# A change to a kernel

A Trainium2 kernel in raw Bass. Each change is traced through the code before it is run; then its result is given, and at the end why.

## The inputs

From the reference program:

~~~python
kernel_name = 'mk_gnn_ffn_d1_gnn_r8_0ffe34'
~~~

The reference program's inputs, by name, type and shape:

~~~text
x: float32 [6250, 256]
src: int32 [100000]
dst: int32 [100000]
L0_gnn_W: float32 [256, 256]
L0_gnn_att_src: float32 [8, 32]
L0_gnn_att_dst: float32 [8, 32]
L0_gnn_bias: float32 [256]
L0_gnn_ln_scale: float32 [256]
L0_gnn_ln_bias: float32 [256]
L0_ffn_W_gat: float32 [256, 16]
L0_ffn_att_src: float32 [4, 4]
L0_ffn_att_dst: float32 [4, 4]
L0_ffn_b_gat: float32 [16]
L0_ffn_ln_gamma: float32 [16]
L0_ffn_ln_beta: float32 [16]
L0_ffn_W1: float32 [4, 256, 512]
L0_ffn_b1: float32 [4, 512]
L0_ffn_W2: float32 [4, 512, 256]
L0_ffn_b2: float32 [4, 256]
L0_ffn_edge_index: int32 [2, 131072]
~~~

## The kernel

This version passes the check below. Parts that the changes do not touch are left out, as marked.

~~~python
import concourse.bass as bass
from concourse import mybir
from contextlib import ExitStack
N = 6250
T = 49
NP = T * 128
D = 256
BLK = 128
CH = 4
NSL = 4
CG = 8
RUN = 7
RING = 6
HB = 512
HC = 344
HW = HC + 50
LAST = N - 1 - 48 * 128
ONE = 2.0 ** 124 * 1024 / 1052
SPREAD = 16.0
PRE2 = 8
LATE = 3
class Tick:
    def __init__(self, sem):
        self.sem, self.n = sem, 0
    def one(self):
        self.n += 1
        return self.sem, 1
    def now(self):
        return self.sem, self.n
class Graph:
    pass
def build(nc, x_d, src_d, dst_d, W_d, as_d, ad_d, bias_d, lns_d, lnb_d, Wg_d, gas_d, gad_d, bg_d, gam_d, bet_d,
# ... lines 33 to 35 left out
    ALU = mybir.AluOpType
    ACT = mybir.ActivationFunctionType
    X = mybir.AxisListType.X
    ctx = ExitStack()
    with ctx:
        def sb(name, shape, dt=f32):
            return ctx.enter_context(nc.sbuf_tensor(name, shape, dt))
        def pb(name, shape, dt=f32):
            return ctx.enter_context(nc.psum_tensor(name, shape, dt))
        def sem(name):
            return ctx.enter_context(nc.semaphore(name))
        def sems(names):
            return [sem(n) for n in names.split()]
# ... lines 49 to 52 left out
        for q in (g1, g2):
# ... lines 54 to 61 left out
            q.table = nc.dram_tensor(f"table{q.n}", (NP, q.P), f32).ap()
            q.asrc = nc.dram_tensor(f"asrc{q.n}", (NP, q.H), f32).ap()
            q.tm_d = nc.dram_tensor(f"tm{q.n}", (2 * q.K * 128,), i16).ap()
# ... lines 65 to 77 left out
        def runs_of(i):
            return range(0 if i == 0 else (CG * i - 1) // RUN + 1, (CG * i + CG - 1) // RUN + 1)
        ROUNDS = NC2 // W2
# ... lines 81 to 85 left out
        Y_d = nc.dram_tensor("Y", (25, 4, 128, 2 * D), f32).ap()
# ... lines 87 to 89 left out
        acc1 = big[:, :].rearrange("p (t r) -> p t r", r=g1.R)
# ... lines 91 to 93 left out
        early = sb("early", [128, 4608])
# ... lines 95 to 106 left out
        b1c = sb("b1c", [128, 4, 4])
        iota = sb("iota", [128, 128])
        ident = sb("ident", [128, 128])
        ident16 = sb("ident16", [128, 128], b16)
        tri = sb("tri", [128, 128])
        ones = sb("ones", [128, 128])
        pidx = sb("pidx", [128, 9])
        rmask = sb("rmask", [128, 1])
        epsc = sb("epsc", [128, 1])
        iota16 = sb("iota16", [128, 1136], f16)
        cnt, tot, pre, nch, dd, off = (sb(n, [128, T]) for n in ("cnt", "tot", "pre", "nch", "dd", "off"))
        junk = sb("junk", [128, 2 * T])
        nchi = sb("nchi", [128, T], i32)
        tcn = sb("tcn", [128, 9])
        t128 = sb("t128", [128, 9])
        small = sb("small", [128, 32])
        small4 = sb("small4", [128, 4 * T])
        mv1 = sb("mv1", [128, T, 2])
        rs1 = sb("rs1", [128, T])
# ... lines 126 to 133 left out
        DR = Sall[:, 2048:3072].bitcast(f16).rearrange("p (s n) -> p s n", s=2)
# ... lines 135 to 144 left out
        dlT_d = nc.dram_tensor("dlT1", (NC1, 128), f16).ap()
        bst = Sall[:, 392:392 + 6 * T].rearrange("p (t w) -> p t w", w=6)
        tab3 = g2.dl[:, 0:600].bitcast(b16).rearrange("p (t w h) -> p t w h", w=3, h=8)
        rest3 = Sall[:, 0:400].rearrange("p (t h) -> p t h", h=8)
        ad2 = big[:, T * g1.R:T * g1.R + 128].rearrange("p (c h) -> p c h", h=8)
        sums2 = [asall[:, :, :].rearrange("p t h -> p (t h)")[:, 160 * n:160 * n + 160].rearrange("p (c r) -> p c r", r=20)
                 for n in range(2)]
        zb = sb("zb", [128, NSL, CH, 8])[:, :, :, :]
        zc = sb("zc", [128, NSL, CH, 8])[:, :, :, :]
        rec1 = Sall[:, 0:392].rearrange("p (t h) -> p t h", h=8)
        me, mr, mx = (early[:, 768 * n:768 * n + 768].rearrange("p (s d) -> p s d", s=3) for n in range(3))
        mx3 = early[:, 2304:2816].rearrange("p (s d) -> p s d", s=2)
        hrow2 = early[:, 2816:3328].rearrange("p (s t r) -> p s t r", s=2, t=8)
        bias3, lnb3 = early[:, 4400:4528].bitcast(b16), early[:, 3632:3760].bitcast(b16)
        b3rest, b3part, b3row = Gb[:, 0, 0, 0:256], Gb[:, 1, 0, 0:128].bitcast(b16), Gb[:, 2, 0, 0:128].bitcast(b16)
        ones16 = sb("ones16", [128, 128], b16)
        pbank = [pb(f"pb{i}", [128, 512]) for i in range(8)]
        sbank = [pbank[2], pbank[3], pbank[4]]
        z1b, z1c = (z.rearrange("p s c h -> p (s c h)").rearrange("p (s c h) -> p s c h", s=2, c=CG) for z in (zb, zc))
        def tmp(i, dt, n=1024):
            ap = big[:, i * 1024:i * 1024 + n]
            return ap.bitcast(dt) if dt != f32 else ap
        def xtmp(i, dt, n=1024):
            ap = x_f[:, i * 1024:i * 1024 + n]
            return ap.bitcast(dt) if dt != f32 else ap
# ... lines 170 to 177 left out
        FIRST = 4
        xgroups = [(0, FIRST), (FIRST, 10), (10, 20), (20, 34), (34, T)]
        XEND = [hi - 1 for _, hi in xgroups]
        def stats_by(i):
            return min(FIRST + 2 * (i + 1), i + 20, T)
        XDONE = [min(i for i in range(T) if stats_by(i) >= hi) for _, hi in xgroups]
        NB = 8
# ... lines 185 to 200 left out
        CT = [x_f[:, 7680 + 64 * n:7744 + 64 * n].bitcast(f16) for n in range(2)]
# ... lines 202 to 213 left out
        def turn_at(k):
            return 5 * k + 2
        def column(j):
            return j // HB * HB + j % 16 * (HB // 16) + j % HB // 16
        def hot_at(g):
            return 5 * (g // 4) + g % 4 + 3
# ... lines 220 to 229 left out
        dlT2_d = nc.dram_tensor("dlT2", (K2 * 128, 128), f16).ap()
# ... lines 231 to 236 left out
        NYB = len(Yb)
# ... lines 238 to 244 left out
        NW, NY = len(whole), len(whole) + len(pieces) // 4
        def Y_at(n, ei):
            k = n % NY
            z = whole[k][:, 512 * ei:512 * ei + 512] if k < NW else pieces[4 * (k - NW) + ei]
            return z.rearrange("p (t d) -> p t d", t=2)
        def wait_y(e, n):
            k = n % NY
            e.wait_ge(l_y2[k], (16 if k < NW else 64) * (n // NY + 1) + y_base[k])
# ... lines 253 to 270 left out
        def outs(n):
            return min(8 * (n + 1 - len([k for k in pe_pairs if k <= n])), 4 * (T - len(pe_tiles)))
        def wait_read(e, n):
            if n in pe_pairs:
                e.wait_ge(p_dn, len(downs) + pe_tiles.index((n, 1)) + 1)
            else:
                e.wait_ge(v_out, outs(n))
        l_e1, l_e2, l_w, p_tm, s_map1, s_map2, p_hot = sems("l_e1 l_e2 l_w p_tm s_map1 s_map2 p_hot")
        l_h = sems("l_h0 l_h1 l_h2 l_h3")
        s_c, s_v, s_stage, s_cnt, p_tot, s_flag, s_fold = sems("s_c s_v s_stage s_cnt p_tot s_flag s_fold")
# ... lines 281 to 294 left out
        s_xz, v_mid, a_mid, p_mid, g_mid, s_g, s_b3 = sems("s_xz v_mid a_mid p_mid g_mid s_g s_b3")
# ... lines 296 to 311 left out
        left_d = nc.dram_tensor("left2", (128, J2), i16).ap()
# ... lines 313 to 350 left out
        LATE_FOLD = 48
        LEFT_AT = next(n for n, ops in enumerate(sort_slots) if ("left",) in ops) // CG
        def sort_at(n):
            return sort_slots[n] if n < len(sort_slots) else []
        def ffn_order():
            def up(bi):
                for f in range(4):
                    if groups[blk[bi][1]][1] == 4:
                        yield [("up", bi, f, 0)]
                        yield [("up", bi, f, 1)]
                    else:
                        yield [("up", bi, f, 0), ("up", bi, f, 1)]
            def down(bi):
                for j in range(groups[blk[bi][1]][1]):
                    yield [("down", bi, j)]
# ... lines 366 to 377 left out
        def ffn_at(n):
            return [op for s in ffn_steps[taken[n]:taken[n + 1]] for op in s] if n >= 0 else []
# ... lines 380 to 411 left out
        def sp_rows2(sp, m, n, base):
            r = n - 2 * base
            if r >= 2:
                sp.wait_ge(m["v_st"], r - 1)
            sp.dma_start(DR2[:, n % 2, :], dlT2_d[8 * n:8 * n + 8, :].rearrange("c n -> (c n)").partition_broadcast(128)).then_inc(
                m["l_dr"][n % 2], 16)
# ... lines 418 to 430 left out
        def sp_runs(sp, buf, ap, done):
            for lo, hi in ((0, 96), (96, FULL1)):
                sp.dma_start(buf[lo:hi, :], ap[lo * 896:hi * 896].rearrange("(p j) -> p j", j=896)).then_inc(done, 16)
            sp.dma_start(buf[FULL1:FULL1 + 1, 0:g1.E - 896 * FULL1], ap[896 * FULL1:g1.E].rearrange("(p j) -> p j", p=1)).then_inc(done, 16)
        def sp_far_peaks(sp):
            reg = sp.alloc_register("sp_farp")
            sp.wait_ge(s_flag, 2)
            sp.load([reg], flags[0:1, 1:2])
            with sp.If_ne(reg, 0):
                sp.wait_ge(s_farp, 1)
                sp_runs(sp, farD, dst_d, l_farp)
                sp_runs(sp, farS, src_d, l_farp)
            sp.free_register(reg)
        def sp_far(sp):
            reg = sp.alloc_register("sp_far")
            sp.load([reg], flags[0:1, 0:1])
            with sp.If_ne(reg, 0):
                sp.wait_ge(s_far, 1)
                sp_runs(sp, lastD, dst_d, l_far)
                sp_runs(sp, lastS, src_d, l_far)
                sp.dma_start(x_sb, g1.table.rearrange("(t p) r -> p t r", p=128)[:, :, 0:D]).then_inc(l_far, 16)
                sp.wait_ge(s_far, 2)
            sp.free_register(reg)
# ... lines 454 to 537 left out
            def yload(n):
                k = 1 if n == 24 else 2
                if n >= NY:
                    wait_read(sp, n - NY)
                if n % NY < NW:
                    sp.dma_start(whole[n % NY].rearrange("p (e c) -> p e c", e=4)[:, :, 0:k * D],
                                 Y_d[n, :, :, 0:k * D].rearrange("e p c -> p e c")).then_inc(l_y2[n % NY], 16)
                else:
                    for ei in range(4):
                        sp.dma_start(pieces[4 * (n % NY - NW) + ei][:, 0:k * D], Y_d[n, ei, :, 0:k * D]).then_inc(l_y2[n % NY], 16)
# ... lines 548 to 564 left out
        def sp_true_peaks(sp, q, flagged, ready):
            reg = sp.alloc_register(f"sp_peak{q.n}")
            sp.wait_ge(s_flag, flagged)
            sp.load([reg], flags[0:1, q.n:q.n + 1])
            with sp.If_ne(reg, 0):
                sp.wait_ge(s_ready, ready)
                sp.dma_start(q.asrc.rearrange("(t p) h -> p t h", p=128), asall[:, :, 0:q.H]).then_inc(l_ta[q.n - 1], 16)
            sp.free_register(reg)
# ... lines 573 to 597 left out
                        g.wait_ge(m["p_sm"], W2 * (r - 4) + 7 + k)
                    g.indirect_dma_start(out=Gt2[s][:, k, :], out_offset=None, in_=g2.table,
                                         in_offset=bass.IndirectOffsetOnAxis(ap=g2.idx[:, c:c + 1], axis=0)).then_inc(m["l_g"][s], 16)
        def pool_program(g):
            imp = dict(allow_small_or_imprecise_dtypes=True)
            g.iota(iota[:, :], [[1, 128]], base=0, channel_multiplier=0, **imp).then_inc(s_c, 1)
            g.iota(pidx[:, :], [[128, 9]], base=0, channel_multiplier=1, **imp).then_inc(s_c, 1)
            g.iota(iota16[:, :], [[1, 1136]], base=0, channel_multiplier=0, **imp).then_inc(s_c, 1)
            g.memset(ones[:, :], 1.0).then_inc(s_c, 1)
            g.memset(epsc[:, :], 1e-5).then_inc(s_c, 1)
            g.memset(ones16[:, :], 1.0).then_inc(s_c, 1)
            g.wait_ge(s_c, 6)
            for out, op in ((ident, ALU.is_equal), (tri, ALU.is_gt), (ident16, ALU.is_equal)):
                g.affine_select(out=out[:, :], in_=ones[:, :], compare_op=op, fill=0.0, base=0, pattern=[[1, 128]],
                                channel_multiplier=-1).then_inc(s_c, 1)
            g.affine_select(out=rmask[:, :], in_=ones[:, 0:1], compare_op=ALU.is_gt, fill=0.0, base=N - 48 * 128,
                            pattern=[[0, 1]], channel_multiplier=-1).then_inc(s_c, 1)
            gb = Tick(s_b3)
            g.wait_ge(l_w, 16 * 10)
            for out, row in ((bias3, biasB), (lnb3, lnbB)):
                rest = row
                for n in range(3):
                    g.tensor_copy(b3part, rest).then_inc(*gb.one())
                    g.wait_ge(*gb.now())
                    g.tensor_scalar(out if n == 0 else b3row, b3part, ident[:, n:n + 1], None, ALU.mult).then_inc(*gb.one())
                    if n < 2:
                        g.tensor_tensor(b3rest, rest, b3part, ALU.subtract).then_inc(*gb.one())
                    g.wait_ge(*gb.now())
                    if n:
                        g.tensor_tensor(out, out, b3row, ALU.add).then_inc(*gb.one())
                        g.wait_ge(*gb.now())
                    rest = b3rest
            g.wait_ge(s_map, 3)
            for k in range(4):
                g.wait_ge(l_h[k], 16 * (13 if k == 0 else 12))
            for i in range(NG1):
                for k in range(CG):
                    c = i * CG + k
                    if i >= 4 and k % 2 == 0:
                        g.wait_ge(p_sum, (i - 4) * CG + k + 2)
                    g.indirect_dma_start(out=G1[i % 4][:, k, :], out_offset=None, in_=g1.table,
                                         in_offset=bass.IndirectOffsetOnAxis(ap=g1.idx[:, c:c + 1], axis=0)).then_inc(l_g[i % 4], 16)
            gc = Tick(s_g)
            g.wait_ge(s_xz, 2)
            for kind, n in mid_g:
                if kind == "n":
                    uh = acc1[:, n, 0:256].rearrange("p (h c) -> p h c", c=32)
                    g.tensor_tensor(uh, uh, rec1[:, n, :].unsqueeze(2).broadcast_to([128, 8, 32]), ALU.mult).then_inc(g_mid, 1)
                    continue
                mv, rs, last = (mv2, rs2, "ag") if kind == "p2" else (mv3, rs3, "g3")
                o = slice(GL[n], GE[n] + 1)
                t, h = ((junk[:, o], off[:, o]) if kind == "p2" else (junk[:, T + GL[n]:T + GE[n] + 1], dd[:, o]))
                g.wait_ge(v_mid, v_at[(last, GE[n])])
                g.tensor_scalar(t, mv[:, o, 1], 1e-5, None, ALU.add).then_inc(*gc.one())
                g.wait_ge(*gc.now())
# ... lines 653 to 655 left out
                for step in range(3):
# ... lines 657 to 665 left out
                    else:
                        g.tensor_tensor(rs[:, o], rs[:, o], t, ALU.mult).then_inc(g_mid, 1)
                if kind == "p3":
                    g.tensor_scalar(t, mv[:, o, 0], -1.0, None, ALU.mult).then_inc(*gc.one())
                    g.wait_ge(*gc.now())
                    g.tensor_tensor(nb3[:, o], t, rs[:, o], ALU.mult).then_inc(g_mid, 1)
            g.wait_ge(l_h[0], 16 * 17)
            g.wait_ge(l_h[1], 16 * 15)
            g_edges2(g, main2, 0, ROUNDS, 0)
        def a_features(a, q, i, m, rs, nb):
            if i < T:
                if m >= 2:
                    a.wait_ge(p_tr, m - 1)
                a.activation(xn[:, i % 2, :], x_sb[:, i, :], ACT.Identity, scale=rs[:, i:i + 1], bias=nb[:, i:i + 1]).then_inc(a_xn, 1)
            if 0 <= i - 3 < T:
                m3 = m - 3
                a.wait_ge(p_ft, m3 + 1)
                if m3 >= 4:
                    a.wait_ge(l_h[m3 % 4], 16 * (m3 // 4))
                a.copy(asall[:, m3, 0:8], pbank[2 + m3 % 3][:, 256:264])
                a.copy(hrow[m3 % 4], pbank[2 + m3 % 3][:, 0:q.R]).then_inc(a_hc, 1)
        def a_sort(a, op):
            if op[0] == "turn":
                k = op[1]
                a.wait_ge(p_hot, turn_at(k))
                a.copy(CT[k % 2], hot_bank[:, 0:128]).then_inc(a_av, 1)
            if op[0] == "hot":
                g = op[1]
                a.wait_ge(p_hot, hot_at(g))
                if g >= 4:
                    a.wait_ge(p_pl, 4 * (g - 3))
                a.activation(Av[g % 4], hot_bank[:, :], ACT.Relu).then_inc(a_av, 1)
        def a_ffn(a, op):
            if op[0] == "up" and op[3] == 1:
                _, bi, f, _ = op
                ei, gi = blk[bi]
                n, nt, b = 4 * bi + f, groups[gi][1], 5 + (4 * bi + f) % 2
                a.wait_ge(p_up, n + 1)
                if bi >= 2:
                    a.wait_ge(p_dn, last_down[bi - 2] + 1)
                a.activation(hh[:, bi % 2, f, 0:nt * 128], pbank[b][:, 0:nt * 128], ACT.Gelu,
                             bias=b1c[:, ei, f:f + 1]).then_inc(a_gel, 1)
# ... lines 708 to 710 left out
            def tables(i, u):
                r = i - base
                a.load(regs[u * CH:u * CH + CH], g2.tm[0:1, i * W2 + u * CH:i * W2 + u * CH + CH])
                if u == 0 and r >= 2:
                    a.wait_ge(m["p_ad"], 4 * (r - 2) + 4)
                for k in range(u * CH, u * CH + CH):
                    t = a.copy(tabw[:, i % 2, 24 * k:24 * k + 24],
                               tab3f[:, bass.ds(a.snap(regs[k], min_val=0, max_val=T * 24), 24)])
                t.then_inc(m["a_tw"], 1)
# ... lines 720 to 762 left out
        def scalar_program(a):
            a.wait_ge(s_c, 10)
            def deviations(k):
                lo, hi = xgroups[k]
                a.wait_ge(s_mv, k + 1)
                a.activation(rs1[:, lo:hi], mv1[:, lo:hi, 1], ACT.Sqrt, bias=epsc[:, :]).then_inc(a_rs, 1)
            a.activation(rs1[:, 0:1], epsc[:, :], ACT.Sqrt).then_inc(a_rs, 1)
            a.wait_ge(a_rs, 1)
            deviations(0)
# ... lines 772 to 787 left out
            def first_halves(i):
                for n in runs_of(i):
                    a.load([reg], g1.tm[0:1, 128 * K1 + n:128 * K1 + n + 1])
                    if n >= RING:
                        a.wait_ge(p_ad, (RUN * (n - RING) + RUN - 1) // CG + 1)
                    o = a.snap(reg, min_val=0, max_val=(T - 1) * 48)
                    a.activation(tabr[n % RING], tab31f[:, bass.ds(o, 48)], ACT.Copy, scale=maskA[:, n:n + 1]).then_inc(a_tabA, 1)
                    a.activation(tabs[n % RING], tab31f[:, bass.ds(o + 48, 48)], ACT.Copy, scale=maskB[:, n:n + 1]).then_inc(a_tabA, 1)
# ... lines 796 to 798 left out
            for i in range(NG1 + 1):
# ... lines 800 to 805 left out
                for k in range(CG):
                    if k == 3 and i >= 1:
                        a.wait_ge(v_z, 4 * e + 4)
                        a.activation(G1[e % 4][:, :, 256:264], z1b[:, e % 2, :, :], ACT.Exp).then_inc(a_ex, 1)
                    if k == 4 and i + 1 < NG1:
                        first_halves(i + 1)
# ... lines 812 to 818 left out
                       pbank[5 + k // 4][0:rows, 128 * (k % 4):128 * (k % 4 + kn)]).then_inc(a_d2, 1)
            for kind, i in mid_a:
                u, g = acc1[:, i, 0:256], i
                if kind == "a1":
                    a.wait_ge(l_x2[i // 12], 32)
                    if i >= 3:
                        a.wait_ge(p_mid, p_at[("A", i - 3)])
                    a.activation(mx[:, i % 3, :], x_sb[:, i, :], ACT.Identity, scale=rs1[:, i:i + 1], bias=nb1[:, i:i + 1]).then_inc(a_mid, 1)
                if kind == "e":
                    a.wait_ge(v_mid, v_at[("u", i)])
                    a.activation(me[:, i % 3, :], u, ACT.Exp).then_inc(a_mid, 1)
                if kind == "r":
                    a.wait_ge(v_mid, v_at[("u", i)])
                    a.activation(mr[:, i % 3, :], u, ACT.Relu).then_inc(a_mid, 1)
                if kind == "f1":
                    if group_of(i) < LASTG:
                        a.wait_ge(g_mid, g_at[("p3", group_of(i))])
                    else:
                        a.wait_ge(v_mid, v_at[("p3", LASTG)])
                    if i >= 2:
                        a.wait_ge(p_mid, p_at[("tr", i - 2)])
                    a.activation(mx3[:, i % 2, :], x_sb[:, i, :], ACT.Identity, scale=rs3[:, i:i + 1], bias=nb3[:, i:i + 1]).then_inc(a_mid, 1)
                if kind == "xt":
                    a.wait_ge(p_mid, p_at[("tr", i)])
                    a.copy(xT[:, i, 0:256], pbank[i % 2][:, 0:256]).then_inc(a_mid, 1)
                if kind == "hc":
                    a.wait_ge(p_mid, p_at[("ft", GE[g])])
                    if g >= 2:
                        a.wait_ge(l_h[g % 2], 16 * (13 - g % 2 + g // 2))
                    a.copy(hrow2[:, g % 2, 0:GE[g] - GL[g] + 1, 0:20], mid_F(g)[:, :, 0:20]).then_inc(a_mid, 1)
            a.wait_ge(s_self, 1)
            a.activation(acc2[:, 0:T, 16:20], small4[:, :].rearrange("p (t h) -> p t h", h=4), ACT.Exp).then_inc(a_self, 1)
            a.wait_ge(s_self, 2)
            a.activation(zl, zl, ACT.Exp).then_inc(a_self, 1)
            a.wait_ge(s_start2, 1)
            a.wait_ge(l_h[0], 16 * 17)
# ... lines 855 to 864 left out
            a.wait_ge(s_sc, 2)
            a.activation(late_ct, late_ct, ACT.Sqrt, scale=1.0 / 16, bias=epsc[:, :]).then_inc(a_sc, 1)
            a.wait_ge(s_sc, 3)
            a.activation(late_r1, late_r1, ACT.Exp).then_inc(a_sc, 1)
            a.wait_ge(s_sc, 4)
            for kind, q in out_a:
# ... lines 871 to 890 left out
        GE = [7, 15, 23, 31, 39, 45, 48]
        LASTG = len(GE) - 1
        GL = [0] + [e + 1 for e in GE[:-1]]
        def group_of(i):
            return next(g for g, e in enumerate(GE) if i <= e)
        def mid_order():
            vo, ao, po, go = [], [], [], []
            ready2, ready3, l_next, t_next, f_next, x_next, b_next = -1, -1, 0, 0, 0, 0, 0
            late, late2, late3 = [], [], []
            for k in range(200):
                row = [[], [], []]
                for i in range(0 if k == 0 else k + 9, min(k + 10, T)):
                    go.append(("n", i))
                if k < T:
                    row[0] = [("u", k)]
                if 0 <= k - 2 < T:
                    row[1] = [("s", k - 2), ("st", k - 2), ("ag", k - 2)]
                lt = [i for i in range(l_next, min(l_next + 2, T)) if group_of(i) <= ready2]
                tt = list(range(t_next, l_next))[:2]
                l_next += len(lt)
                t_next += len(tt)
                third = [("l0", i) for i in lt], [("l1", i) for i in lt], [("t3", i) for i in tt], [("g3", i) for i in tt]
                vo += row[1][0:1] + third[0] + row[0] + row[1][1:2] + third[1] + third[2] + row[1][2:3] + third[3]
                for _, i in third[1]:
                    if i == T - 1:
                        vo.append(("mk", i))
                ft = [i for i in range(f_next, min(f_next + 2, T)) if group_of(i) <= ready3]
                xt = list(range(x_next, f_next))
                f_next += len(ft)
                x_next += len(xt)
                for i in range(0 if k == 0 else k + 2, min(k + 3, T)):
                    ao.append(("a1", i))
                    po.append(("A", i))
                bt = list(range(b_next, min(l_next + 2, T)))
                b_next += len(bt)
                if k < T:
                    ao += [("e", k), ("r", k)]
                ao += [("f1", i) for i in ft] + [("xt", i) for i in xt]
                po += [("B", i) for i in bt] + [("tr", i) for i in ft] + [("ft", i) for i in xt]
                for n, g in [x for x in late if x[0] == k]:
                    ao.append(("hc", g))
                for n, g in [x for x in late if x[0] == k - 1]:
                    vo += [("ev", g), ("et", g)]
                late += [(k + 2, group_of(i)) for i in xt if i in GE]
                if k - 2 in GE:
                    last = k - 2 == T - 1
                    (vo if last else go).append(("p2", group_of(k - 2)))
                    late2.append((k if last else k + (3 if k - 2 < 45 else 2), group_of(k - 2)))
                for i in tt:
                    if i in GE:
                        last = i == T - 1
                        (vo if last else go).append(("p3", group_of(i)))
                        late3.append((k if last else k + (3 if i < 45 else 2), group_of(i)))
                ready2 = max([ready2] + [g for n, g in late2 if n == k])
                ready3 = max([ready3] + [g for n, g in late3 if n == k])
                if x_next == T and all(x[0] < k for x in late):
                    return vo, ao, po, go
        B3 = 2 * (3 + 3 + 2 + 2)
        mid_v, mid_a, mid_p, mid_g = mid_order()
        v_at, a_at, p_at, g_at = ({op: n + 1 for n, op in enumerate(o)} for o in (mid_v, mid_a, mid_p, mid_g))
        def mid_A(i):
            return pbank[5 + i % 2][:, 0:256]
        def mid_B(i):
            return pbank[(7, 4)[i % 2]][:, 0:256]
        def mid_F(g):
            return pbank[2 + g % 2][:, 0:24 * (GE[g] - GL[g] + 1)].rearrange("p (t c) -> p t c", c=24)
        def p_features(pe, q, Wx, i, m):
            M = q.F + 2 * q.H
            if i < T:
                pe.wait_ge(a_xn, m + 1)
                if m >= 2:
# ... lines 962 to 975 left out
        def p_map_row(pe, q, made, value, banks):
            pe.wait_ge(made, value)
            for k in range(q.K):
                t = pe.matmul(pbank[banks[k // 4]][0:1, 128 * (k % 4):128 * (k % 4) + 128], tcn[:, k:k + 1], ident[:, :],
                              start=True, stop=True)
            t.then_inc(p_tm, 1)
        def p_peaks(pe, q, n):
            H = q.H
            pe.wait_ge(s_pk, 2 * n + 1)
            pe.transpose(pbank[4][0:2 * H, 0:128], small[:, 0:2 * H], ident[:, :]).then_inc(p_pk, 1)
            pe.wait_ge(s_pk, 2 * n + 2)
            pe.matmul(pbank[4][:, 128:128 + 2 * H], ones[0:2 * H, :], small[0:2 * H, 0:2 * H], start=True, stop=True).then_inc(p_pk, 1)
        def peak_views(q):
            H = q.H
            return (Sb[:, 0, 1, 0:1], Sb[:, 0, 1, 8:8 + H],
                    (x_f[:, 1024:] if q.n == 1 else early)[:, 0:q.NCH * H].rearrange("p (c h) -> p c h", h=H), Sb[:, 1, 0, :],
                    Sb[:, 2:4, :, :].rearrange("p s c n -> p (s c n)")[:, 0:H * 128].rearrange("p (h n) -> p h n", n=128))
        def p_true_peaks(pe, q, flagged, ready):
            H = q.H
# ... lines 995 to 998 left out
            with pe.If_ne(reg, 0):
                pe.wait_ge(s_ready, ready)
                with pe.Fori(0, q.NCH) as i:
                    pe.wait_ge(xs["v"], 5)
                    for h in range(H):
                        pe.transpose(pbank[h // 4][:, 128 * (h % 4):128 * (h % 4) + 128], ZH[:, h, :], ident[:, :]).then_inc(xs["p"], 1)
                    pe.wait_ge(xs["p"], H)
                    pe.sem_inc(xs["end_p"], 1)
# ... lines 1007 to 1011 left out
        def p_far_sources(pe, width):
            with pe.Fori(0, T) as t:
                pe.wait_ge(xo["v"], 3)
                pe.transpose(pbank[0][:, 0:128], farH, ident[:, :]).then_inc(xo["p"], 1)
                pe.wait_ge(xo["v"], 4)
                pe.matmul(pbank[1][:, 0:width], farHT, farTab[:, 0:width], start=True, stop=True).then_inc(xo["p"], 1)
                pe.wait_ge(xo["p"], 2)
                pe.sem_inc(xo["end_p"], 1)
                pe.wait_ge(xo["go_p"], 1)
                pe.sem_clear(xo["go_p"])
# ... lines 1022 to 1055 left out
        def p_left_sources(pe):
            with pe.Fori(0, T) as t:
                pe.wait_ge(xo["v"], 2)
                pe.transpose(pbank[0][:, 0:128], leftS, ident[:, :]).then_inc(xo["p"], 1)
                pe.wait_ge(xo["v"], 3)
                pe.matmul(pbank[1][:, 0:20], leftST, leftTab, start=True, stop=True).then_inc(xo["p"], 1)
                pe.wait_ge(xo["p"], 2)
                pe.sem_inc(xo["end_p"], 1)
                pe.wait_ge(xo["go_p"], 1)
                pe.sem_clear(xo["go_p"])
# ... lines 1066 to 1100 left out
        def p_sort(pe, op):
# ... lines 1102 to 1141 left out
            if op[0] == "place":
                j = op[1]
                n, w = j % NB, j // HB
                A = Av[j // 4 % 4][:, j % 4 * 128:j % 4 * 128 + 128]
# ... lines 1146 to 1177 left out
            def lookups(n):
                i, u = divmod(n, 4)
                r = i - base
                pe.wait_ge(m["a_tw"], n - 4 * base + 1)
                pe.wait_ge(m["v_st"], 2 * r + u // 2 + 1)
                if r >= 2:
                    pe.wait_ge(m["v_z"], 4 * (r - 2) + 1)
                for k in range(u * CH, u * CH + CH):
                    t = pe.matmul(pbank[i % 2][:, 24 * k:24 * k + 24], ST2[:, k // 8, k % 8, :], tabw[:, i % 2, 24 * k:24 * k + 24],
                                  start=True, stop=True)
                t.then_inc(m["p_ad"], 1)
# ... lines 1189 to 1209 left out
        def tensor_program(pe):
            pe.wait_ge(s_c, 10)
            for i in range(T + 2):
                p_features(pe, g1, Wx1, i, i)
                if i == 10:
                    pe.wait_ge(s_cnt, 1)
                    pe.matmul(pbank[7][:, 128:129], ones[:, :], small[:, 0:1], start=True, stop=True)
                    pe.matmul(pbank[7][:, 0:128], dF[:, 0:1].broadcast_to([128, 128]), ident[:, :], start=True, stop=True).then_inc(p_tot, 1)
                if i == 24:
                    pe.wait_ge(s_map, 1)
# ... lines 1220 to 1261 left out
                t = pe.transpose(pbank[5 + k // 4][0:n, 128 * (k % 4):128 * (k % 4) + 128], g2.dl[:, 128 * k:128 * k + n], ident[:, :])
                if k % 4 == 3 or k == K2 - 1:
                    t.then_inc(p_d2, 1)
            pe.wait_ge(a_d2, 3)
            pe.wait_ge(s_b3, B3)
            pe.wait_ge(s_fold, 2)
            for kind, i in mid_p:
                if kind == "A":
                    pe.wait_ge(a_mid, a_at[("a1", i)])
                    if i >= 2:
                        pe.wait_ge(v_mid, v_at[("u", i - 2)])
                    pe.matmul(mid_A(i), ident[:, :], mx[:, i % 3, :], start=True, stop=False)
                    pe.matmul(mid_A(i), ones16[:, :], bias3, start=False, stop=True).then_inc(p_mid, 1)
                if kind == "B":
                    pe.wait_ge(a_mid, a_at[("a1", i)])
                    if i >= 2:
                        pe.wait_ge(v_mid, v_at[("l1", i - 2)])
                    pe.matmul(mid_B(i), ident[:, :], x_sb[:, i, :], start=True, stop=False)
                    pe.matmul(mid_B(i), ones16[:, :], lnb3, start=False, stop=True).then_inc(p_mid, 1)
                if kind == "tr":
                    pe.wait_ge(a_mid, a_at[("f1", i)])
                    if i >= 2:
                        pe.wait_ge(a_mid, a_at[("xt", i - 2)])
                    for k in range(2):
                        t = pe.transpose(pbank[i % 2][:, k * 128:k * 128 + 128], mx3[:, i % 2, k * 128:k * 128 + 128], ident[:, :])
                    t.then_inc(p_mid, 1)
                if kind == "ft":
                    g = group_of(i)
                    pe.wait_ge(a_mid, a_at[("xt", i)])
                    if i == GL[g] and g >= 2:
                        pe.wait_ge(v_mid, v_at[("et", g - 2)])
                        pe.wait_ge(a_mid, a_at[("hc", g - 2)])
                    for k in range(2):
                        t = pe.matmul(mid_F(g)[:, i - GL[g], :], xT[:, i, k * 128:k * 128 + 128], Wx2[:, k, :], start=k == 0, stop=k == 1)
                    t.then_inc(p_mid, 1)
            pe.wait_ge(v_mid, len(mid_v))
            pe.matmul(pbank[7][:, 0:20], ident[:, LAST:LAST + 1].broadcast_to([128, 128]), acc2[:, T - 1, 0:20], start=True,
# ... lines 1299 to 1308 left out
            for q, (n, j) in enumerate(pe_tiles):
# ... lines 1310 to 1314 left out
                for ei in range(4):
                    pe.matmul(pbank[q % 2][:, 0:D], diag[:, q % 2, ei, :], Y_at(n, ei)[:, j, :], start=ei == 0, stop=False)
                pe.matmul(pbank[q % 2][:, 0:D], ident[:, :], x_sb[:, 2 * n + j, :], start=False, stop=True).then_inc(p_dn, 1)
        def vector_program(v):
            c = Tick(s_v)
            def tile_counts(q, made):
                for k in range(q.K):
                    v.tensor_scalar(junk[:, 0:q.n * T], q.cum[:, :], pidx[:, k:k + 1], 0.0, ALU.is_le, ALU.add,
                                    accum_out=tcn[:, k:k + 1]).then_inc(*c.one())
                    v.wait_ge(*c.now())
                v.tensor_scalar(t128[:, 0:q.K], pidx[:, 0:q.K], q.cum[:, T - 1:T], -float(T), ALU.is_ge, ALU.mult).then_inc(*c.one())
                v.wait_ge(*c.now())
                v.tensor_tensor(tcn[:, 0:q.K], tcn[:, 0:q.K], t128[:, 0:q.K], ALU.add).then_inc(*c.one())
                v.wait_ge(*c.now())
                v.sem_inc(made, 1)
# ... lines 1330 to 1332 left out
            def stats(j):
                if j % 12 == 0:
                    v.wait_ge(l_x2[j // 12], 16)
                v.bn_stats(bst[:, j, :], x_sb[:, j, :]).then_inc(*c.one())
            def whole_stats(j):
                v.wait_ge(*c.now())
                v.bn_aggr(mv1[:, j, :], bst[:, j, :]).then_inc(*((s_mv, 1) if j in XEND else c.one()))
            v.wait_ge(s_c, 10)
            for j in range(FIRST):
                stats(j)
# ... lines 1343 to 1393 left out
            def add(m):
                rg = 4 * (m // 4 % 2)
                if m % 4 == 0:
                    v.load(regs[rg:rg + 4], g1.tm[0:1, m:m + 4])
                if m == 0:
                    v.wait_ge(a_rs, 1 + len(xgroups) + 11)
                v.wait_ge(p_sum, RUN * (m + 1))
                if m:
                    v.wait_ge(v_add, 2 * m)
                o = v.snap(regs[rg + m % 4], min_val=0, max_val=(T - 1) * g1.R)
                for mask, tile in ((maskA, big[:, bass.ds(o, g1.R)]), (maskB, big[:, bass.ds(o + g1.R, g1.R)])):
                    v.scalar_tensor_tensor(tile, sbank[m % 3][:, 0:g1.R], mask[:, m:m + 1], tile, ALU.mult, ALU.add).then_inc(v_add, 1)
            def terms(e):
                v.wait_ge(p_ad, e + 1)
                if e:
                    v.wait_ge(v_z, 4 * e)
                v.tensor_reduce(adt[:, :, :], pbank[1][:, 0:CG * 48].rearrange("p (c w h) -> p c h w", w=3, h=16), X,
                                ALU.add).then_inc(v_z, 1)
            def rows(i):
                s = i % 2
                v.wait_ge(l_dr[s], 16 * (i // 2 + 1))
                if i >= 2:
                    v.wait_ge(p_tp, i - 1)
                v.tensor_scalar(ST1[:, s, :, :].rearrange("p c n -> p (c n)"), DR[:, s, :], pidx[:, 0:1], None,
                                ALU.is_equal).then_inc(v_oT, 1)
            def score(e):
                s = e % 2
                ar, zt = z1c[:, s, :, :], z1b[:, s, :, :]
                v.wait_ge(l_g[e % 4], 16 * CG * (e // 4 + 1))
                v.wait_ge(v_z, 4 * e + 1)
                v.tensor_tensor(ar, G1[e % 4][:, :, 256:264], adt[:, :, 0:8], ALU.add).then_inc(v_z, 1)
                v.wait_ge(v_z, 4 * e + 2)
                v.scalar_tensor_tensor(ar, ar, 0.2, ar, ALU.mult, ALU.max).then_inc(v_z, 1)
                v.wait_ge(v_z, 4 * e + 3)
                if e >= 2:
                    v.wait_ge(a_ex, e - 1)
                v.tensor_tensor(zt, ar, adt[:, :, 8:16], ALU.subtract).then_inc(v_z, 1)
            def messages(e, h):
                o = slice(2 * h, 2 * h + 2)
                hv = G1[e % 4][:, o, 0:256].rearrange("p c (h k) -> p c h k", k=32)
                if h == 0:
                    v.wait_ge(a_ex, e + 1)
                v.tensor_tensor(hv, hv, G1[e % 4][:, o, 256:264].unsqueeze(3).broadcast_to([128, 2, 8, 32]), ALU.mult).then_inc(v_msg, 1)
# ... lines 1437 to 1459 left out
            rec = rec1
            v.wait_ge(l_left, 16)
            v.memset(x_sb[:, T - 1, :], 0.0).then_inc(s_xz, 1)
            v.wait_ge(v_add, 2 * NSUM1)
            v.tensor_scalar(rec[:, :, :], acc1[:, 0:T, 256:264], 1e-16, None, ALU.add).then_inc(*c.one())
            v.wait_ge(*c.now())
            v.reciprocal(rec[:, :, :], rec[:, :, :]).then_inc(s_xz, 1)
            for kind, i in mid_v:
                u, g = acc1[:, i, 0:256], i
                if kind == "u":
                    v.wait_ge(g_mid, g_at[("n", i)])
                    v.wait_ge(p_mid, p_at[("A", i)])
                    v.tensor_tensor(u, u, mid_A(i), ALU.add).then_inc(v_mid, 1)
                if kind == "s":
                    v.wait_ge(a_mid, a_at[("r", i)])
                    v.scalar_tensor_tensor(u, me[:, i % 3, :], 1.0, mr[:, i % 3, :], ALU.min, ALU.add).then_inc(v_mid, 1)
                if kind == "st":
                    v.wait_ge(v_mid, v_at[("s", i)])
                    v.bn_stats(bst[:, i, :], u).then_inc(v_mid, 1)
                if kind == "ag":
                    v.wait_ge(v_mid, v_at[("st", i)])
                    v.bn_aggr(mv2[:, i, :], bst[:, i, :]).then_inc(v_mid, 1)
                if kind in ("p2", "p3"):
                    mv, rs, behind = (mv2, rs2, "ag") if kind == "p2" else (mv3, rs3, "g3")
                    o = slice(GL[i], GE[i] + 1)
                    t, h = ((junk[:, o], off[:, o]) if kind == "p2" else (junk[:, T + GL[i]:T + GE[i] + 1], dd[:, o]))
                    v.wait_ge(v_mid, v_at[(behind, GE[i])])
                    v.tensor_scalar(t, mv[:, o, 1], 1e-5, None, ALU.add).then_inc(*c.one())
                    v.wait_ge(*c.now())
# ... lines 1489 to 1504 left out
                if kind == "l0":
                    if group_of(i) < LASTG:
                        v.wait_ge(g_mid, g_at[("p2", group_of(i))])
                    else:
                        v.wait_ge(v_mid, v_at[("p2", LASTG)])
                    v.scalar_tensor_tensor(u, u, mv2[:, i, 0:1], lnsB, ALU.subtract, ALU.mult).then_inc(v_mid, 1)
                if kind == "l1":
                    v.wait_ge(v_mid, v_at[("l0", i)])
                    v.wait_ge(p_mid, p_at[("B", i)])
                    v.scalar_tensor_tensor(x_sb[:, i, :], u, rs2[:, i:i + 1], mid_B(i), ALU.mult, ALU.add).then_inc(v_mid, 1)
                if kind == "mk":
                    v.wait_ge(v_mid, v_at[("l1", i)])
                    v.tensor_scalar(x_sb[:, i, :], x_sb[:, i, :], rmask[:, :], None, ALU.mult).then_inc(v_mid, 1)
                if kind == "t3":
                    v.wait_ge(v_mid, v_at[("mk" if i == T - 1 else "l1", i)])
                    v.bn_stats(bst[:, i, :], x_sb[:, i, :]).then_inc(v_mid, 1)
                if kind == "g3":
                    v.wait_ge(v_mid, v_at[("t3", i)])
                    v.bn_aggr(mv3[:, i, :], bst[:, i, :]).then_inc(v_mid, 1)
                if kind == "ev":
                    v.wait_ge(a_mid, a_at[("hc", g)])
                    v.tensor_copy(acc2[:, GL[g]:GE[g] + 1, 0:20], mid_F(g)[:, :, 0:20]).then_inc(v_mid, 1)
                if kind == "et":
# ... lines 1528 to 1543 left out
            v.wait_ge(*c.now())
            v.scalar_tensor_tensor(zo, zo, 0.2, zo, ALU.mult, ALU.max).then_inc(*c.one())
            v.scalar_tensor_tensor(zl, zl, 0.2, zl, ALU.mult, ALU.max).then_inc(*c.one())
            v.wait_ge(*c.now())
# ... lines 1548 to 1573 left out
            def bc16(ap):
                return ap.unsqueeze(1).broadcast_to([128, T, 16])
            def col(ap, n):
                return ap.unsqueeze(2).broadcast_to([128, T, n])
            def heads(ap):
                return ap.rearrange("p t (h c) -> p t h c", c=4)
# ... lines 1580 to 1645 left out
        def v_map_row(v, q, made, value, banks, w):
            v.wait_ge(p_tm, value)
            for n, bank in enumerate(banks):
                m = min(512, 128 * q.K - 512 * n)
                o = w * 128 * q.K + 512 * n
                v.tensor_scalar(q.tmf[0:1, o:o + m], pbank[bank][0:1, 0:m], float(2 * q.H if w else q.AR), None,
                                ALU.mult).then_inc(made, 1)
# ... lines 1653 to 1710 left out
        def rstd(v, c, mv, rs, nb, lo, hi, n):
            v.wait_ge(a_rs, n)
            v.reciprocal(rs[:, lo:hi], rs[:, lo:hi]).then_inc(*c.one())
            v.wait_ge(*c.now())
            v.scalar_tensor_tensor(nb[:, lo:hi], mv[:, lo:hi, 0], -1.0, rs[:, lo:hi], ALU.mult, ALU.mult).then_inc(s_nb, 1)
        def shift_table(v, c, q, n):
            H = q.H
# ... lines 1718 to 1738 left out
        def finish_shift(v, c, q):
            H = q.H
# ... lines 1741 to 1758 left out
        def v_true_peaks(v, q, own):
            H = q.H
# ... lines 1761 to 2026 left out
        def v_sort(v, c, op, tile_counts):
# ... lines 2028 to 2234 left out
            if op[0] == "decode":
                w, step = op[1], op[2]
                R, E, M, L, A, Q = (t.bitcast(i32) for t in dcd)
# ... lines 2238 to 2292 left out
        def v_ffn(v, op):
            if op[0] == "down":
                _, bi, j = op
                ei = blk[bi][0]
                n = downs[(bi, j)]
                sl = slot_of[n] % NYB
                v.wait_ge(p_dn, n + 1)
                if slot_of[n] >= NYB:
                    v.wait_ge(l_y[sl], 16 * (slot_of[n] // NYB))
                v.tensor_tensor(Yb[sl][:, j % 2, :], pbank[(4, 7)[n % 2]][:, 0:D], b2B[:, ei, :], ALU.add).then_inc(v_y, 1)
        def v_edges2(v, m, lo, hi, base, fill, tag):
            regs = [v.alloc_register(f"dvr{tag}_{k}") for k in range(8)]
            nf = 0
            def onehot(n):
                i, u = divmod(n, 4)
                r = n - 4 * base
                if r >= 8:
                    v.wait_ge(m["p_sm"], (r - 8) * CH + CH)
                v.tensor_tensor(S2[:, i % 2, u * CH:u * CH + CH, :], iota16[:, 0:128].unsqueeze(1).broadcast_to([128, CH, 128]),
                                g2.dl16[:, n * CH:n * CH + CH].unsqueeze(2).broadcast_to([128, CH, 128]),
                                ALU.is_equal).then_inc(m["v_oh"], 1)
            def rows(i, h):
                r = 2 * (i - base) + h
                v.wait_ge(m["l_dr"][h], 16 * (i - base + 1))
                if r >= 2:
                    v.wait_ge(m["p_ad"], 2 * (r - 2) + 2)
                v.tensor_scalar(ST2[:, h, :, :].rearrange("p c n -> p (c n)"), DR2[:, h, :], pidx[:, 0:1], None,
                                ALU.is_equal).then_inc(m["v_st"], 1)
# ... lines 2321 to 2333 left out
            def messages(i):
                r, G = i - base, Gt2[i % 3]
                hv = G[:, :, 0:16].rearrange("p c (h k) -> p c h k", k=4)
                G = G[:, :, 0:20]
# ... lines 2338 to 2352 left out
            def whole(n):
                v.wait_ge(m["p_sm"], 8 * (n - 2 * base) + 8)
                v.tensor_reduce(sums2[n % 2], pbank[2 + n % 2][:, 0:480].rearrange("p (c w r) -> p c r w", w=3, r=20), X,
                                ALU.add).then_inc(m["v_wh"], 1)
            def add(c):
                rc = c - base * W2
                rg = 4 * (c // CH % 2)
                if c % CH == 0:
                    v.load(regs[rg:rg + 4], g2.tm[0:1, c:c + CH])
                if rc % 8 == 0:
                    v.wait_ge(m["v_wh"], rc // 8 + 1)
                if rc:
                    v.wait_ge(m["v_ad"], rc)
                o = acc2f[:, bass.ds(v.snap(regs[rg + c % CH], min_val=0, max_val=T * g2.AR), 20)]
                v.tensor_tensor(o, o, sums2[c // 8 % 2][:, c % 8, :], ALU.add).then_inc(m["v_ad"], 1)
# ... lines 2368 to 2398 left out
        def _(e):
            sync_program(e)
        @block.scalar
        def _(e):
            scalar_program(e)
        @block.vector
        def _(e):
            vector_program(e)
        @block.tensor
        def _(e):
            tensor_program(e)
        @block.gpsimd
        def _(e):
            pool_program(e)
_INS = ['x', 'src', 'dst', 'L0_gnn_W', 'L0_gnn_att_src', 'L0_gnn_att_dst', 'L0_gnn_bias', 'L0_gnn_ln_scale',
        'L0_gnn_ln_bias', 'L0_ffn_W_gat', 'L0_ffn_att_src', 'L0_ffn_att_dst', 'L0_ffn_b_gat', 'L0_ffn_ln_gamma',
        'L0_ffn_ln_beta', 'L0_ffn_W1', 'L0_ffn_b1', 'L0_ffn_W2', 'L0_ffn_b2', 'L0_ffn_edge_index']
def kernel(**inputs):
# ... lines 2417 to 2422 left out
    for name in _INS:
        a = _np.ascontiguousarray(inputs[name])
        arrays[f"in_{name}_dram"] = a
        args.append(nc.dram_tensor(f"in_{name}_dram", a.shape, _mybir.dt.from_np(a.dtype), kind="ExternalInput").ap())
    args.append(nc.dram_tensor("out_0_dram", (N, D), _mybir.dt.float32, kind="ExternalOutput").ap())
# ... lines 2428 to 2431 left out
~~~

## The check

Each version is built for the chip and then run in the instruction-level simulator with its race detector on. The run must end, and the outputs must be finite and agree with the reference within bounds. A version can fail by a data race, a semaphore race, a deadlock, NaN or inf, wrong values, a read of memory that it has not written, or a refusal by the build. The simulator fills memory that was never written with NaN and refuses most reads of bytes that still belong to an earlier tile.

## Change 1, to the kernel above

~~~diff
--- before.py
+++ after.py
@@ -113,6 +113,7 @@
         pidx = sb("pidx", [128, 9])
         rmask = sb("rmask", [128, 1])
         epsc = sb("epsc", [128, 1])
+        less1 = sb("less1", [128, 1])
         iota16 = sb("iota16", [128, 1136], f16)
         cnt, tot, pre, nch, dd, off = (sb(n, [128, T]) for n in ("cnt", "tot", "pre", "nch", "dd", "off"))
         junk = sb("junk", [128, 2 * T])
@@ -152,7 +153,7 @@
         zb = sb("zb", [128, NSL, CH, 8])[:, :, :, :]
         zc = sb("zc", [128, NSL, CH, 8])[:, :, :, :]
         rec1 = Sall[:, 0:392].rearrange("p (t h) -> p t h", h=8)
-        me, mr, mx = (early[:, 768 * n:768 * n + 768].rearrange("p (s d) -> p s d", s=3) for n in range(3))
+        me, mx = (early[:, 768 * n:768 * n + 768].rearrange("p (s d) -> p s d", s=3) for n in range(2))
         mx3 = early[:, 2304:2816].rearrange("p (s d) -> p s d", s=2)
         hrow2 = early[:, 2816:3328].rearrange("p (s t r) -> p s t r", s=2, t=8)
         bias3, lnb3 = early[:, 4400:4528].bitcast(b16), early[:, 3632:3760].bitcast(b16)
@@ -604,7 +605,8 @@
             g.iota(pidx[:, :], [[128, 9]], base=0, channel_multiplier=1, **imp).then_inc(s_c, 1)
             g.iota(iota16[:, :], [[1, 1136]], base=0, channel_multiplier=0, **imp).then_inc(s_c, 1)
             g.memset(ones[:, :], 1.0).then_inc(s_c, 1)
-            g.memset(epsc[:, :], 1e-5).then_inc(s_c, 1)
+            g.memset(epsc[:, :], 1e-5)
+            g.memset(less1[:, :], -1.0).then_inc(s_c, 1)
             g.memset(ones16[:, :], 1.0).then_inc(s_c, 1)
             g.wait_ge(s_c, 6)
             for out, op in ((ident, ALU.is_equal), (tri, ALU.is_gt), (ident16, ALU.is_equal)):
@@ -627,6 +629,7 @@
                         g.tensor_tensor(out, out, b3row, ALU.add).then_inc(*gb.one())
                         g.wait_ge(*gb.now())
                     rest = b3rest
+            g.tensor_scalar(bias3, bias3, ident[:, 3:4], None, ALU.add).then_inc(*gb.one())
             g.wait_ge(s_map, 3)
             for k in range(4):
                 g.wait_ge(l_h[k], 16 * (13 if k == 0 else 12))
@@ -825,11 +828,10 @@
                         a.wait_ge(p_mid, p_at[("A", i - 3)])
                     a.activation(mx[:, i % 3, :], x_sb[:, i, :], ACT.Identity, scale=rs1[:, i:i + 1], bias=nb1[:, i:i + 1]).then_inc(a_mid, 1)
                 if kind == "e":
-                    a.wait_ge(v_mid, v_at[("u", i)])
-                    a.activation(me[:, i % 3, :], u, ACT.Exp).then_inc(a_mid, 1)
-                if kind == "r":
-                    a.wait_ge(v_mid, v_at[("u", i)])
-                    a.activation(mr[:, i % 3, :], u, ACT.Relu).then_inc(a_mid, 1)
+                    a.wait_ge(p_mid, p_at[("A", i)])
+                    if i >= 3:
+                        a.wait_ge(v_mid, v_at[("s", i - 3)])
+                    a.activation(me[:, i % 3, :], mid_A(i), ACT.Exp, bias=less1[:, :]).then_inc(a_mid, 1)
                 if kind == "f1":
                     if group_of(i) < LASTG:
                         a.wait_ge(g_mid, g_at[("p3", group_of(i))])
@@ -898,11 +900,9 @@
             ready2, ready3, l_next, t_next, f_next, x_next, b_next = -1, -1, 0, 0, 0, 0, 0
             late, late2, late3 = [], [], []
             for k in range(200):
-                row = [[], [], []]
+                row = [[], []]
                 for i in range(0 if k == 0 else k + 9, min(k + 10, T)):
                     go.append(("n", i))
-                if k < T:
-                    row[0] = [("u", k)]
                 if 0 <= k - 2 < T:
                     row[1] = [("s", k - 2), ("st", k - 2), ("ag", k - 2)]
                 lt = [i for i in range(l_next, min(l_next + 2, T)) if group_of(i) <= ready2]
@@ -910,7 +910,7 @@
                 l_next += len(lt)
                 t_next += len(tt)
                 third = [("l0", i) for i in lt], [("l1", i) for i in lt], [("t3", i) for i in tt], [("g3", i) for i in tt]
-                vo += row[1][0:1] + third[0] + row[0] + row[1][1:2] + third[1] + third[2] + row[1][2:3] + third[3]
+                vo += row[1][0:1] + third[0] + row[1][1:2] + third[1] + third[2] + row[1][2:3] + third[3]
                 for _, i in third[1]:
                     if i == T - 1:
                         vo.append(("mk", i))
@@ -924,7 +924,7 @@
                 bt = list(range(b_next, min(l_next + 2, T)))
                 b_next += len(bt)
                 if k < T:
-                    ao += [("e", k), ("r", k)]
+                    ao += [("e", k)]
                 ao += [("f1", i) for i in ft] + [("xt", i) for i in xt]
                 po += [("B", i) for i in bt] + [("tr", i) for i in ft] + [("ft", i) for i in xt]
                 for n, g in [x for x in late if x[0] == k]:
@@ -945,11 +945,11 @@
                 ready3 = max([ready3] + [g for n, g in late3 if n == k])
                 if x_next == T and all(x[0] < k for x in late):
                     return vo, ao, po, go
-        B3 = 2 * (3 + 3 + 2 + 2)
+        B3 = 2 * (3 + 3 + 2 + 2) + 1
         mid_v, mid_a, mid_p, mid_g = mid_order()
         v_at, a_at, p_at, g_at = ({op: n + 1 for n, op in enumerate(o)} for o in (mid_v, mid_a, mid_p, mid_g))
         def mid_A(i):
-            return pbank[5 + i % 2][:, 0:256]
+            return pbank[5 + i % 2][:, 256 * (i // 2 % 2):256 * (i // 2 % 2) + 256]
         def mid_B(i):
             return pbank[(7, 4)[i % 2]][:, 0:256]
         def mid_F(g):
@@ -1268,9 +1268,11 @@
             for kind, i in mid_p:
                 if kind == "A":
                     pe.wait_ge(a_mid, a_at[("a1", i)])
-                    if i >= 2:
-                        pe.wait_ge(v_mid, v_at[("u", i - 2)])
+                    if i >= 4:
+                        pe.wait_ge(v_mid, v_at[("s", i - 4)])
+                    pe.wait_ge(g_mid, g_at[("n", i)])
                     pe.matmul(mid_A(i), ident[:, :], mx[:, i % 3, :], start=True, stop=False)
+                    pe.matmul(mid_A(i), ident[:, :], acc1[:, i, 0:256], start=False, stop=False)
                     pe.matmul(mid_A(i), ones16[:, :], bias3, start=False, stop=True).then_inc(p_mid, 1)
                 if kind == "B":
                     pe.wait_ge(a_mid, a_at[("a1", i)])
@@ -1466,13 +1468,10 @@
             v.reciprocal(rec[:, :, :], rec[:, :, :]).then_inc(s_xz, 1)
             for kind, i in mid_v:
                 u, g = acc1[:, i, 0:256], i
-                if kind == "u":
-                    v.wait_ge(g_mid, g_at[("n", i)])
+                if kind == "s":
                     v.wait_ge(p_mid, p_at[("A", i)])
-                    v.tensor_tensor(u, u, mid_A(i), ALU.add).then_inc(v_mid, 1)
-                if kind == "s":
-                    v.wait_ge(a_mid, a_at[("r", i)])
-                    v.scalar_tensor_tensor(u, me[:, i % 3, :], 1.0, mr[:, i % 3, :], ALU.min, ALU.add).then_inc(v_mid, 1)
+                    v.wait_ge(a_mid, a_at[("e", i)])
+                    v.scalar_tensor_tensor(u, me[:, i % 3, :], 1.0, mid_A(i), ALU.min, ALU.max).then_inc(v_mid, 1)
                 if kind == "st":
                     v.wait_ge(v_mid, v_at[("s", i)])
                     v.bn_stats(bst[:, i, :], u).then_inc(v_mid, 1)
~~~

### Trace

1. Hunks in order.
   - `less1`: new [128,1] fp32 tile.
   - `me, mx`: `mr` goes, and `mx` moves from `early` columns 1536:2304 to 768:1536.
   - Pool: the memset of `epsc` loses its increment and the memset of `less1` carries it.
   - Pool: one more `tensor_scalar` on `bias3`, with one more `s_b3` increment.
   - ACT: `e` reads `mid_A(i)` in PSUM with bias −1, and `r` goes.
   - `mid_order`: `u` and `r` go from the orders.
   - `B3`: plus 1.
   - `mid_A`: banks 5 and 6 are split into halves of 256 columns.
   - PE: `A` waits on `s(i-4)` and `n(i)`, and adds a matmul of `acc1`.
   - DVE: `u` goes, and `s` reads `me` and `mid_A(i)`.

2. Arithmetic. Does the new formula give the old value? `bias3` holds the three bf16 parts on partitions 0, 1 and 2. Adding `ident[:, 3:4]` puts 1.0 on row 3, and the `ones16` matmul sums the rows, so `mid_A` = u + 1. `Exp` with bias −1 gives exp(u). For u > 0, max(min(exp(u),1), u+1) = u+1, and the old value was 1+u. For u < 0 it is exp(u), because exp(u) ≥ u+1; the old value was exp(u)+0. The values agree.

3. `B3`. Per row: n=0 gives 3 increments, n=1 gives 4, n=2 gives 3, so 10 a row and 20 in all, which equals 2*(3+3+2+2). The new instruction is the 21st, and PE waits for 21. Before it, `g.wait_ge(*gb.now())` follows the last `add`, so its read of `bias3` is ordered.

4. `epsc` without its own increment. The counts are iota, pidx, iota16, ones, less1, ones16, which is six and matches `g.wait_ge(s_c, 6)`. ACT reads `epsc` and `less1` after `s_c` ≥ 10. Could `epsc` still be in flight then? The Trainium skill's GPSIMD page says that each core takes instruction N+1 only after its share of N, and that completion needs all eight cores. The `less1` increment therefore follows every core's share of `epsc`. Closed.

5. `mx` in 768:1536. The first writes are a1(0), a1(1) and a1(2), held by `l_x2[0]` ≥ 32 and ACT's program order. Formerly this range was first written by `r`, after `u`. Whether an earlier holder of these columns is still alive depends on aliases in left-out lines; no printed line shows one. `me` is first written after A(0), which needs n(0), hence `s_xz` 2 and all of `v_add`.

6. Reuse of `me` and `mx`. e(3) writes slot 0 after s(0) by `v_at[("s", i - 3)]`. a1(3) writes `mx` slot 0 after A(0). For i=48, e waits on s(45) and a1 on A(45). Both rings are covered.

7. `acc1`. n(i) on Pool writes it, A(i) on PE waits on `g_at[("n", i)]`, and s(i) on DVE overwrites it after `p_at[("A", i)]`, which the last of A's three matmuls increments. The Trainium skill's TensorE page states that matmuls complete in program order. Padding rows go through an identity matmul now, where a NaN would spread; the old path multiplies the same rows by `rmask`, which would also keep a NaN, so finite rows are already presupposed.

8. Deadlock. In row k, PE does A(k+2), which needs s(k-2), placed first in DVE's row k. That s needs e(k-2), in ACT's row k-2, and A(k-2), in PE's row k-4. n(k+2) is in Pool's row k-7 or row 0. e(k) needs s(k-3), in DVE's row k-1. For the last trip, A(48) needs s(44) and n(48), both earlier. No cycle appears.

9. Operands. `Exp` from PSUM to SBUF with an SBUF bias pointer is legal on ScalarE. `s` has one PSUM input and one SBUF input, which VectorE accepts. The added matmul is fp32 from SBUF, 256 columns, within one bank.

10. Accumulate flags. A(2) with `start=True` clears the bits of bank 5, both halves. A(0) has finished its three matmuls, and data stay. A(4) reuses half 0 after s(0), and s(0) itself follows e(0). The bytes of each half are ordered.

11. Banks rather than bytes. A(0) is bank 5 columns 0:256, A(2) is bank 5 columns 256:512, A(4) is bank 5 columns 0:256 again. Can PE write A(2) while ACT reads A(0)? ACT's row 0 is a1(0), a1(1), a1(2), then e(0). PE's A(2) waits for a1(2) and n(2), with no `s` wait because i < 4. Neither wait follows e(0). e(0) waits only for A(0). So e(0) reading bank 5 and A(2) writing bank 5 have no order.

12. Middle trip, i=20: A(20) is in bank 5 and waits for s(16), a1(20) and n(20). e(18) and s(18) read bank 5. ACT's row 18 is a1(20), then e(18), so a1(20) releases PE just as e(18) starts. s(18) comes in DVE's row 20 and is also unordered with A(20). Further, e(20) waits for s(17) only, so ACT's read for 20 and DVE's read for 18 may meet in bank 5. Last trip: A(48) against e(46), the same.

13. Does a wait elsewhere close this? The old `A` waited for `u(i-2)`, the only reader of the bank besides PE, so whole banks were exclusive. That wait is removed with `u`. The Trainium skill's PSUM page says that two engines in one bank and quadrant collide even at disjoint columns, reads against reads included, and that hardware does not arbitrate. All these accesses cover 128 partitions, so no quadrant separates them. The surrounding code orders by bank: `ev` waits for `hc` although both only read `mid_F`.

14. Weighing. Values, counts, rings and cycles hold. The open fault is unordered access by PE, ACT and DVE to banks 5 and 6, repeated over nearly all 49 tiles, with a1(k+2) released immediately before e(k). The unseen aliases of `early` are a lesser risk. The forecast is a PSUM bank conflict, reported as a data race; the doubt is whether the detector judges by bank or only by bytes.

Verdict before the run: it fails with a data race (chance of passing: 36 in 100).

### Result

The version failed with a data race.

~~~text
PsumBankConflict: PSUM bank conflict (core 0): Activation READ(pb5) and the earlier PE WRITE(pb5) both use PSUM bank 5, partitions 0-31, and nothing orders them: the earlier instruction is PE instruction #5004 and engine Activation is only synchronized with PE instructions through #4998.
Prior Instruction I-37503 :  PE Matmult out=[dt.float32@pb5_set+256:[[512, 128], [1, 256]]] in=[dt.bfloat16@early_set+8800:[[9216, 128], [1, 256]], dt.bfloat16@ones16_set:[[128, 128], [1, 128]]] start_tensor_calc=False stop_tensor_calc=True tile_size=(128, 128) tile_position=(0, 0)  update:S[p_mid]++1
Current Instruction I-4466 : ACT Activation wait:S[p_mid]>=1 out=[dt.float32@early_set:[[4608, 128], [1, 256]]] in=[dt.float32@pb5_set:[[512, 128], [1, 256]], dt.float32@less1_set:[[1, 128], [1, 1]], 1, 0] func=ActivationFunctionType.Exp  update:S[a_mid]++1
~~~

## Trying a fix

Step 11 found this: ACT #I-4466 is e(0) reading `pb5`, and PE #5004 is A(2)'s `bias3` matmul at `pb5_set+256`. The repair is to make A(i) wait for s(i-2), with s(k) in the old `u` slot, because in row k+2 that wait can close a cycle through `l1` and B.

~~~diff
--- before.py
+++ after.py
@@ -904,6 +904,8 @@
                 for i in range(0 if k == 0 else k + 9, min(k + 10, T)):
                     go.append(("n", i))
+                if k < T:
+                    row[0] = [("s", k)]
                 if 0 <= k - 2 < T:
-                    row[1] = [("s", k - 2), ("st", k - 2), ("ag", k - 2)]
+                    row[1] = [("st", k - 2), ("ag", k - 2)]
                 lt = [i for i in range(l_next, min(l_next + 2, T)) if group_of(i) <= ready2]
                 tt = list(range(t_next, l_next))[:2]
@@ -911,5 +913,5 @@
                 t_next += len(tt)
                 third = [("l0", i) for i in lt], [("l1", i) for i in lt], [("t3", i) for i in tt], [("g3", i) for i in tt]
-                vo += row[1][0:1] + third[0] + row[1][1:2] + third[1] + third[2] + row[1][2:3] + third[3]
+                vo += third[0] + row[0] + row[1][0:1] + third[1] + third[2] + row[1][1:2] + third[3]
                 for _, i in third[1]:
                     if i == T - 1:
@@ -950,5 +952,5 @@
         v_at, a_at, p_at, g_at = ({op: n + 1 for n, op in enumerate(o)} for o in (mid_v, mid_a, mid_p, mid_g))
         def mid_A(i):
-            return pbank[5 + i % 2][:, 256 * (i // 2 % 2):256 * (i // 2 % 2) + 256]
+            return pbank[5 + i % 2][:, 0:256]
         def mid_B(i):
             return pbank[(7, 4)[i % 2]][:, 0:256]
@@ -1269,6 +1271,6 @@
                 if kind == "A":
                     pe.wait_ge(a_mid, a_at[("a1", i)])
-                    if i >= 4:
-                        pe.wait_ge(v_mid, v_at[("s", i - 4)])
+                    if i >= 2:
+                        pe.wait_ge(v_mid, v_at[("s", i - 2)])
                     pe.wait_ge(g_mid, g_at[("n", i)])
                     pe.matmul(mid_A(i), ident[:, :], mx[:, i % 3, :], start=True, stop=False)
~~~

A(i) now follows s(i-2), which follows e(i-2), so each of banks 5 and 6 has one user at a time. In row k, A(k+2) needs s(k) from DVE's row k and e(k) from ACT's row k; these need PE rows only up to k-2 (in rows 0 and 1, A(0) and A(1), which stand before A(2)), so no cycle appears. Counts come from the rebuilt orders. Left-out aliases of the moved `mx` and the padding rows through the new matmul remain smaller risks. Chance of passing: 87 in 100.

The patched version passed the check.

The run confirms that the build, the race detector and the reference accept the new waits and order; it was not run on a chip. The patch cures the fault. It gives up the halves of banks 5 and 6 that let PE write ahead of s(i-2), and the two rows between `e` and `s`: s(k) now stands in the same row as e(k). By the code, the halves could stay under the same wait. No run tested the hunks apart.

## Why change 1 failed

The deciding rule is in both the message and the Trainium skill's PSUM page: two engines may not share a bank and quadrant unordered, even at disjoint columns. Before the change, `A(i)` waited for `u(i-2)`, the bank's reader, which covered the whole bank. On a chip, overlap raises `PSUM_COLLISION` and can return wrong read data, so harm is possible.

The trace in hindsight. The forecast was right. Step 11 decided it with the very pair, and step 13 named the bank rule. Step 12 is false in "e(20) waits for s(17) only": `e` also has `a.wait_ge(p_mid, p_at[("A", i)])`, and `A(20)` waits for `s(16)`; `s(18)` stays unordered all the same. Step 13 is false in "only reader of the bank besides PE": PE cannot read PSUM, so `u` was the only reader. The result settles the doubt in step 14: the detector judges by bank. The pass of the patched version, with these lines unchanged, settles step 4's `epsc` and step 5's `mx` place, which rested on left-out aliases, for the simulator. Step 8's absence of a cycle was not run to its end in the failing version; the pass shows it only for the patched order.

To carry over. When a PSUM bank is split into halves to run further ahead, check that every engine's access to either half is ordered against the others by bank and quadrant; waits that protect only the reused bytes do not suffice.
